# A change to a kernel

A Trainium2 kernel in Tile for eight cores. Each change is traced through the code before it is run; then its result is given, and at the end why.

## The reference

~~~python
import numpy as np
import jax
import jax.numpy as jnp
def _softmax(x, axis=-1):
    return jax.nn.softmax(x, axis=axis)
def _gelu(x):
    return jax.nn.gelu(x, approximate=True)
def _silu(x):
    return jax.nn.silu(x)
def _sigmoid(x):
    return jax.nn.sigmoid(x)
def _layernorm(x, axis=-1, eps=1e-05):
    m = jnp.mean(x, axis=axis, keepdims=True)
    v = jnp.var(x, axis=axis, keepdims=True)
    return (x - m) / jnp.sqrt(v + eps)
def _scatter_add(tgt, idx, src, axis=0):
    return tgt.at[idx].add(src)
def _segment_sum(src, seg, n):
    return jax.ops.segment_sum(src, seg, n)
kernel_name = 'mk_seq_preln_d1_jaxref_r8_d914cf'
def setup_float32(seed: int=0):
    np.random.seed(seed)
    _w = jnp.asarray
    def _L0_attn_setup():
        import jax, jax.numpy as jnp
        import numpy as np
        N_HEADS = 16
        HEAD_DIM = 64
        DIM = 128
        BATCH = 2
        SEQ = 256
        key = jax.random.key(0)
        ks = jax.random.split(key, 6)
        hd = N_HEADS * HEAD_DIM
        scale_in = 1.0 / np.sqrt(DIM)
        scale_out = 1.0 / np.sqrt(hd)
        return {'x': jax.random.normal(ks[0], (BATCH, SEQ, DIM), dtype=jnp.float32), 'Wq': jax.random.normal(ks[1], (DIM, hd), dtype=jnp.float32) * scale_in, 'Wk': jax.random.normal(ks[2], (DIM, hd), dtype=jnp.float32) * scale_in, 'Wv': jax.random.normal(ks[3], (DIM, hd), dtype=jnp.float32) * scale_in, 'Wo': jax.random.normal(ks[4], (hd, DIM), dtype=jnp.float32) * scale_out, 'bo': jnp.zeros((DIM,), dtype=jnp.float32)}
    _L0_attn_in = _L0_attn_setup()
    def _L0_ffn_setup():
        import jax, jax.numpy as jnp
        import numpy as np
        NUM_EXPERTS = 160
        TOP_K = 8
        ROUTED_SCALE = 2.5
        HIDDEN = 128
        INTER = 64
        key = jax.random.key(0)
        ks = jax.random.split(key, 7)
        B, S = (1, 256)
        return {'hidden_states': jax.random.normal(ks[0], (B, S, HIDDEN), dtype=jnp.float32), 'router_w': jax.random.normal(ks[1], (NUM_EXPERTS, HIDDEN), dtype=jnp.float32) * 0.02, 'expert_bias': jnp.zeros((NUM_EXPERTS,), dtype=jnp.float32), 'w_gate': jax.random.normal(ks[2], (NUM_EXPERTS, INTER, HIDDEN), dtype=jnp.float32) * 0.02, 'w_down': jax.random.normal(ks[3], (NUM_EXPERTS, HIDDEN, INTER), dtype=jnp.float32) * 0.02, 'w_gate_shared': jax.random.normal(ks[4], (INTER, HIDDEN), dtype=jnp.float32) * 0.02, 'w_down_shared': jax.random.normal(ks[5], (HIDDEN, INTER), dtype=jnp.float32) * 0.02}
    _L0_ffn_in = _L0_ffn_setup()
    _d = {'L0_attn_x': _L0_attn_in['x'], 'L0_attn_Wq': _L0_attn_in['Wq'], 'L0_attn_Wk': _L0_attn_in['Wk'], 'L0_attn_Wv': _L0_attn_in['Wv'], 'L0_attn_Wo': _L0_attn_in['Wo'], 'L0_attn_bo': _L0_attn_in['bo'], 'L0_ffn_router_w': _L0_ffn_in['router_w'], 'L0_ffn_expert_bias': _L0_ffn_in['expert_bias'], 'L0_ffn_w_gate': _L0_ffn_in['w_gate'], 'L0_ffn_w_down': _L0_ffn_in['w_down'], 'L0_ffn_w_gate_shared': _L0_ffn_in['w_gate_shared'], 'L0_ffn_w_down_shared': _L0_ffn_in['w_down_shared']}
    _x0 = _d['L0_attn_x']
    _d['L0_attn_x'] = jax.random.normal(jax.random.fold_in(jax.random.key(0), 1), (16, 256, 128), dtype=_x0.dtype)
    del _x0
    return _d
def reference_float32(L0_attn_x, L0_attn_Wq, L0_attn_Wk, L0_attn_Wv, L0_attn_Wo, L0_attn_bo, L0_ffn_router_w, L0_ffn_expert_bias, L0_ffn_w_gate, L0_ffn_w_down, L0_ffn_w_gate_shared, L0_ffn_w_down_shared):
    def _L0_attn_ref(x, Wq, Wk, Wv, Wo, bo):
        import jax, jax.numpy as jnp
        import numpy as np
        N_HEADS = 16
        HEAD_DIM = 64
        DIM = 128
        BATCH = 2
        SEQ = 256
        b, s, _ = x.shape
        q = (x @ Wq).reshape(b, s, N_HEADS, HEAD_DIM)
        k = (x @ Wk).reshape(b, s, N_HEADS, HEAD_DIM)
        v = (x @ Wv).reshape(b, s, N_HEADS, HEAD_DIM)
        dot = jnp.einsum('bihd,bkhd->bhik', q, k)
        w = jax.nn.softmax(dot / jnp.sqrt(jnp.float32(HEAD_DIM)), axis=-1)
        a = jnp.einsum('bhij,bjhd->bihd', w, v)
        a = a.reshape(b, s, N_HEADS * HEAD_DIM)
        return a @ Wo + bo
    def _L0_ffn_ref(hidden_states, router_w, expert_bias, w_gate, w_down, w_gate_shared, w_down_shared):
        import jax, jax.numpy as jnp
        import numpy as np
        NUM_EXPERTS = 160
        TOP_K = 8
        ROUTED_SCALE = 2.5
        HIDDEN = 128
        INTER = 64
        B, S, H = hidden_states.shape
        x = hidden_states.reshape(-1, H)
        T = x.shape[0]
        logits = x @ router_w.T + expert_bias[None, :]
        probs = jax.nn.sigmoid(logits)
        top_w, top_idx = jax.lax.top_k(probs, TOP_K)
        top_w = top_w / (jnp.sum(top_w, axis=-1, keepdims=True) + 1e-09)
        top_w = top_w * ROUTED_SCALE
        combine = jnp.zeros((T, NUM_EXPERTS), dtype=x.dtype)
        combine = combine.at[jnp.arange(T)[:, None], top_idx].set(top_w)
        h1 = jax.nn.silu(jnp.einsum('th,eih->eti', x, w_gate))
        h1w = h1 * combine.T[:, :, None]
        routed = jnp.einsum('eti,ehi->th', h1w, w_down)
        shared = jax.nn.silu(x @ w_gate_shared.T) @ w_down_shared.T
        return (routed + shared).reshape(B, S, H)
    x = L0_attn_x
    x = x + _L0_attn_ref(_layernorm(x, axis=-1), L0_attn_Wq, L0_attn_Wk, L0_attn_Wv, L0_attn_Wo, L0_attn_bo)
    x = x + _L0_ffn_ref(_layernorm(x, axis=-1), L0_ffn_router_w, L0_ffn_expert_bias, L0_ffn_w_gate, L0_ffn_w_down, L0_ffn_w_gate_shared, L0_ffn_w_down_shared)
    return x
_drawn_inputs = setup_float32
def setup_float32(seed=0):
    import zlib
    import numpy as np
    out = dict(_drawn_inputs(seed))
    spreads = {'L0_attn_bo': (0.0, 0.1), 'L0_ffn_expert_bias': (0.0, 0.578)}
    factors = {'L0_ffn_router_w': 3.685,
     'L0_ffn_w_gate': 3.522,
     'L0_ffn_w_down': 3.508,
     'L0_ffn_w_gate_shared': 3.117,
     'L0_ffn_w_down_shared': 3.07}
    for name, (base, spread) in spreads.items():
        noise = np.random.default_rng([zlib.crc32(name.encode()), seed]).standard_normal(out[name].shape)
        drawn = base * np.exp(spread * noise) if base else spread * noise
        out[name] = jnp.asarray(drawn.astype(out[name].dtype))
    for name, factor in factors.items():
        out[name] = (out[name] * factor).astype(out[name].dtype)
    return out
def setup_inputs():
    return {k: jnp.asarray(v).astype(jnp.bfloat16) for k, v in setup_float32(0).items()}
def reference(**inputs):
    out = reference_float32(**{k: v.astype(jnp.float32) for k, v in inputs.items()})
    return jax.tree.map(lambda v: v.astype(jnp.bfloat16), out)
~~~

## The kernel

This version passes the check below. Lines that stand in the diff are not repeated here, as marked.

~~~python
# ... lines 1 to 3 stand in the diff
BF = mybir.dt.bfloat16
F32 = mybir.dt.float32
# ... lines 6 to 11 stand in the diff
        "L0_attn_x": (MESH, None, None),
        "L0_ffn_w_gate": (MESH, None, None),
        "L0_ffn_w_down": (MESH, None, None),
    }
def kernel(tc, ins, outs):
    nc = tc.nc
    x_in = ins["L0_attn_x"]
    out = outs[0]
    NT, NB, H, D, E, NP = 4, 2, 16, 64, 160, 8
    groups = [list(range(8))]
    from contextlib import ExitStack
    ctx = ExitStack()
    with ctx:
# ... lines 25 to 51 stand in the diff
        rw_b = const.tile([32, 128], BF, name="rw_b")
        nc.sync.dma_start(out=rw_a[:], in_=ins["L0_ffn_router_w"][0:128, :])
        nc.sync.dma_start(out=rw_b[:], in_=ins["L0_ffn_router_w"][128:160, :])
        wo = const.tile([128, 8, 128], BF, name="wo")
        nc.sync.dma_start(out=wo[:], in_=ins["L0_attn_Wo"][:, :].rearrange("(k p) d -> p k d", p=128))
        wgs = const.tile([64, 128], BF, name="wgs")
        wds = const.tile([128, 64], BF, name="wds")
        nc.sync.dma_start(out=wgs[:], in_=ins["L0_ffn_w_gate_shared"][:, :])
        nc.sync.dma_start(out=wds[:], in_=ins["L0_ffn_w_down_shared"][:, :])
        eb_b = const.tile([128, E], BF, name="eb_b")
        nc.sync.dma_start(out=eb_b[:], in_=ins["L0_ffn_expert_bias"][:].partition_broadcast(128))
# ... lines 63 to 90 stand in the diff
                    scalar2=rs[:, i : i + 1],
# ... lines 92 to 300 stand in the diff
~~~

## The check

Each version is built for the chip and then run in the instruction-level simulator with its race detector on. The run must end, and the outputs must be finite and agree with the reference within bounds. A version can fail by a data race, a semaphore race, a deadlock, NaN or inf, wrong values, a read of memory that it has not written, or a refusal by the build. The simulator fills memory that was never written with NaN and refuses most reads of bytes that still belong to an earlier tile. Tile gives a tile its slot at its first write; tiles of one tag take their slots in the order in which the code first writes them, while other ready work may be reordered; a deadlock over slots is found when the kernel is built.

## Change 1, to the kernel above

~~~diff
--- before.py
+++ after.py
@@ -1,3 +1,4 @@
+import re
 import concourse.bass as bass
 from concourse import mybir
 from concourse.masks import make_identity
@@ -6,6 +7,23 @@
 ACTF = mybir.ActivationFunctionType
 ALU = mybir.AluOpType
 AX = mybir.AxisListType
+ORDER = """
+xT0 xTc0 xT1 q02 xTc1 k00 q02e k03 k10 k00e k03e q01 k10e k01 q01e q03 k01e q00 q03e k02 A1 k02e q00e v10 A3 E1 v10e v01 k13 wg1 v01e E3 q11
+A7 k13e wg0 wg1e q11e A4 v00 E7 wg0e wd1 wd0 v00e E4 k12 A2 wd0e B1 E2 wd1e A6 B4 N1 q12 E6 N4 A0 q13 q12e v31 E0 A5 k12e v11 q13e v31e B0
+v11e A14 N0 v20 E5 v30 v20e B3 B2 v30e N3 B6 A15 E14 N2 sw N6 T0 E15 swc A11 B7 T0e E11 B5 k11 N7 O0 k11e v21 A10 X0 v21e A13 N5 q10 E10 B11
+La0 T1 N11 E13 B14 A9 q10e B10 E9 Lb0 A12 T1e R0 E12 Rc0 A8 N14 L0 O1 Lg0 E8 N10 B9 G0 Ka0 Th0 B12 Pb0 N9 G1 U0 Kb0 B8 X1 B13 N12 C0 La1 S10
+N13 Ss0 gt0 G2 U1 C0e S20 B15 N8 U2 G3 N15 T2 U3 Lb1 gs0 G4 T2e R1 T3 U4 Rc1 G5 Sx0 T3e L1 S11 G6 U5 Lg1 O3 Ka1 U6 O2 M0 G7 X3 Ss1 X2 Th1 M1
+G8 Pb1 U7 S21 La2 D0 Sx1 D1 U8 M2 G9 La3 gt1 D2 U9 Kb1 gs1 G10 M3 C1 U10 G11 Lb3 C1e D3 U11 M4 G12 Lb2 R3 D4 M5 U12 G13 Rc3 M6 L3 R2 G14 U13
+Rc2 M7 L2 D5 U14 Lg2 D6 Lg3 M8 D7 Th2 Th3 Ka2 D8 Pb3 Pb2 M9 S13 gt2 G15 Ss3 gs2 G16 U15 M10 D9 Ka3 S12 U16 S23 D10 Sx3 G17 M11 Ss2 gt3 G18
+Kb3 U17 M12 S22 C3 gs3 U18 D11 C3e G19 M13 G20 U19 F0 D12 M14 D13 U20 Sx2 M15 G21 D14 Kb2 U21 M16 C2 M17 D15 C2e G22 D16 M18 U22 G23 M19 D17
+U23 G24 D18 U24 G25 D19 U25 G26 F1 M20 U26 G27 D20 M21 U27 G28 M22 D21 U28 G29 M23 D22 U29 M24 G30 D23 M25 U30 G31 M26 D24 U31 G32 M27 D25
+U32 G33 M28 D26 U33 G34 M29 D27 U34 G35 M30 D28 U35 D29 M31 G36 F2 M32 G37 U36 D30 D31 U37 M33 D32 M34 D33 M35 G38 G39 M36 U38 D34 D35 U39
+M37 D36 M38 D37 M39 D38 D39 F3
+"""
+ENG = dict(p.split(":") for p in """
+q00e:D k00e:A q01e:D k01e:A q02e:A k02e:A q03e:D k03e:D v00e:D v01e:D v10e:D v11e:A q10e:D k10e:A q11e:D k11e:D q12e:D k12e:D q13e:A k13e:D
+v20e:D v21e:A v30e:A v31e:D wg0e:D wd0e:D wg1e:A wd1e:D T0e:D C0e:D T1e:D C1e:D T2e:D C2e:D T3e:D C3e:D
+""".split())
 MESH = ("core_a", "core_b", "hbm")
 def input_shard_spec():
     return {
@@ -25,27 +43,25 @@
         const = ctx.enter_context(tc.tile_pool(name="const", bufs=1))
         work = ctx.enter_context(tc.tile_pool(name="work", bufs=2))
         pexp = ctx.enter_context(tc.tile_pool(name="pexp", bufs=5))
-        cbp = ctx.enter_context(tc.tile_pool(name="cbp", bufs=11))
-        moe = ctx.enter_context(tc.tile_pool(name="moe", bufs=4))
+        cbp = ctx.enter_context(tc.tile_pool(name="cbp", bufs=12))
+        moe = ctx.enter_context(tc.tile_pool(name="moe", bufs=3))
         dram = ctx.enter_context(tc.tile_pool(name="dram", bufs=1, space=bass.MemoryType.DRAM))
-        ps2 = ctx.enter_context(tc.tile_pool(name="ps2", bufs=3, space=bass.MemoryType.PSUM))
-        ps1 = ctx.enter_context(tc.tile_pool(name="ps1", bufs=2, space=bass.MemoryType.PSUM))
+        ps2 = ctx.enter_context(tc.tile_pool(name="ps2", bufs=2, space=bass.MemoryType.PSUM))
+        ps1 = ctx.enter_context(tc.tile_pool(name="ps1", bufs=4, space=bass.MemoryType.PSUM))
         x_sb = const.tile([128, NT, 128], BF, name="x_sb")
         nc.sync.dma_start(
             out=x_sb[:].rearrange("p (b t) d -> p b (t d)", b=2), in_=x_in[:, :, :].rearrange("b (p t) d -> p b (t d)", t=2)
         )
-        wg_n = const.tile([128, 10, 128], BF, name="wg_n")
-        nc.scalar.dma_start(
-            out=wg_n[:], in_=ins["L0_ffn_w_gate"][:, :, :].rearrange("(k a) i h -> (a i) k h", a=2)
-        )
-        wd_n = const.tile([128, 20, 64], BF, name="wd_n")
-        nc.sync.dma_start(out=wd_n[:], in_=ins["L0_ffn_w_down"][:, :, :].rearrange("e h i -> h e i"))
         wq = const.tile([128, 1024], BF, name="wq")
         wk = const.tile([128, 1024], BF, name="wk")
         wv = const.tile([128, 1024], BF, name="wv")
         nc.scalar.dma_start(out=wq[:], in_=ins["L0_attn_Wq"][:, :])
         nc.sync.dma_start(out=wk[:], in_=ins["L0_attn_Wk"][:, :])
         nc.scalar.dma_start(out=wv[:], in_=ins["L0_attn_Wv"][:, :])
+        wg_n = const.tile([128, 10, 128], BF, name="wg_n")
+        nc.sync.dma_start(out=wg_n[:], in_=ins["L0_ffn_w_gate"][:, :, :].rearrange("e i h -> (e i) h").rearrange("(p f) h -> p f h", f=10))
+        wd_n = const.tile([128, 20, 64], BF, name="wd_n")
+        nc.sync.dma_start(out=wd_n[:], in_=ins["L0_ffn_w_down"][:, :, :].rearrange("e h i -> h e i"))
         bo_b = const.tile([128, 128], BF, name="bo_b")
         nc.sync.dma_start(out=bo_b[:], in_=ins["L0_attn_bo"][:].partition_broadcast(128))
         rw_a = const.tile([128, 128], BF, name="rw_a")
@@ -63,28 +79,42 @@
         ident = const.tile([128, 128], BF, name="ident")
         make_identity(nc, ident[:])
         mhalf = const.tile([128, NT], F32, name="mhalf")
-        nc.vector.memset(mhalf[:], -0.5)
         warm = const.tile([128, 512], BF, name="warm")
-        nc.vector.memset(warm[:], 0.0)
-        va = const.tile([128, NT, H, 65], BF, name="va")
+        va = [[const.tile([128, 8, 65], BF, name=f"va{t}{h}") for h in range(2)] for t in range(NT)]
         wgsT = const.tile([128, 128], BF, name="wgsT")
         wdsT = const.tile([128, 128], BF, name="wdsT")
-        pwarm = ps2.tile([128, 2, 512], F32, name="pwarm", tag="two")
-        for i in range(10):
-            nc.tensor.matmul(pwarm[:, 0, :], lhsT=warm[:, 0:128], rhs=warm[:], start=True, stop=True)
-        def layernorm(src, dst, n):
-            st = work.tile([128, n, 6], F32, name="ln_st")
-            mv = work.tile([128, n, 2], F32, name="ln_mv")
+        xn = const.tile([128, NT, 128], BF, name="xn")
+        xnT = [const.tile([128, 256], BF, name=f"xnT{b}") for b in range(NB)]
+        wmine = [const.tile([128, 10, 128], BF, name=f"wmine{h}") for h in range(2)]
+        wallg = const.tile([128, 8, 1280], BF, name="wallg")
+        walld = const.tile([128, 8, 1280], BF, name="walld")
+        qT = [[const.tile([128, 2, 256], BF, name=f"qT{b}{h}") for h in range(4)] for b in range(NB)]
+        kT = [[const.tile([128, 2, 256], BF, name=f"kT{b}{h}") for h in range(4)] for b in range(NB)]
+        xb = [const.tile([128, 128], F32, name=f"xb{g}") for g in range(NT)]
+        rwT = const.tile([128, E], BF, name="rwT")
+        x1 = [const.tile([128, 128], F32, name=f"x1{g}") for g in range(NT)]
+        gs = [const.tile([128, 1], F32, name=f"gs{g}") for g in range(NT)]
+        x2T = [const.tile([128, 128], BF, name=f"x2T{g}") for g in range(NT)]
+        rcs = const.tile([128, NT, H], F32, name="rcs")
+        ob = [const.tile([128, 2, 128], BF, name=f"ob{b}") for b in range(NB)]
+        oall = [const.tile([128, 8, 256], BF, name=f"oall{b}") for b in range(NB)]
+        cbq = []
+        st = {}
+        def ln_stats(src, n):
+            stt = work.tile([128, n, 6], F32, name="ln_st", tag="ln_st")
+            mv = work.tile([128, n, 2], F32, name="ln_mv", tag="ln_mv")
             for i in range(n):
-                nc.vector.bn_stats(out=st[:, i, :], in_=src[:, i, :])
+                nc.vector.bn_stats(out=stt[:, i, :], in_=src[:, i, :])
             for i in range(n):
-                nc.vector.bn_aggr(out=mv[:, i, :], in_=st[:, i, :])
-            rs = work.tile([128, n], F32, name="ln_rs")
-            ve = work.tile([128, n], F32, name="ln_ve")
+                nc.vector.bn_aggr(out=mv[:, i, :], in_=stt[:, i, :])
+            ve = work.tile([128, n], F32, name="ln_ve", tag="ln_ve")
             nc.vector.tensor_scalar_add(ve[:], mv[:, :, 1], 1e-5)
+            rs = work.tile([128, n], F32, name="ln_rs", tag="ln_rs")
             nc.gpsimd.tensor_tensor(out=rs[:], in0=ve[:], in1=mhalf[:, 0:n], op=ALU.pow)
+            return mv, rs
+        def ln_apply(src, dst, n, mv, rs, eng=nc.vector):
             for i in range(n):
-                nc.vector.tensor_scalar(
+                eng.tensor_scalar(
                     out=dst[:, i, :],
                     in0=src[:, i, :],
                     scalar1=mv[:, i, 0:1],
@@ -92,209 +122,287 @@
                     op0=ALU.subtract,
                     op1=ALU.mult,
                 )
-        xn = const.tile([128, NT, 128], BF, name="xn")
-        layernorm(x_sb, xn, NT)
-        xnT = const.tile([128, 512], BF, name="xnT")
-        pt = ps1.tile([128, 512], BF, name="pt", tag="one")
-        for i in range(NT):
-            nc.tensor.transpose(pt[:, i * 128 : (i + 1) * 128], xn[:, i, :], ident[:])
-        nc.vector.tensor_copy(xnT[:], pt[:])
-        wmine = const.tile([128, 2, 10, 128], BF, name="wmine")
-        wflat = wmine[:].rearrange("p s k f -> p (s k) f")
-        for k0, k1 in ((0, 8), (8, 10), (10, 18), (18, 20)):
-            pw = ps1.tile([128, 8, 128], BF, name="pw", tag="one")
-            for k in range(k0, k1):
-                src = wg_n[:, k, :] if k < 10 else wd_n[:, 2 * (k - 10) : 2 * (k - 10) + 2, :].rearrange("p a i -> p (a i)")
-                nc.tensor.transpose(pw[:, k - k0, :], src, ident[:])
-            nc.scalar.copy(wflat[:, k0:k1, :], pw[:, 0 : k1 - k0, :])
-        wall = const.tile([128, 8, 2 * 10 * 128], BF, name="wall")
-        mine2 = wmine[:].rearrange("p s k f -> p (s k f)")
-        with tc.collective(replica_groups=groups, shared_outs=[wall[:]], sems=1) as cc:
-            (recv,) = cc.sems
-            inc = cc.remote_dma_broadcast_einops(wall[:], mine2, remote_sem=recv, repeat="R p f -> S p R f")
-            cc.wait_inc(recv, inc, acquire=[wall[:]])
-        def wgT(t):
-            r, k = divmod(t, 10)
-            return wall[:, r, k * 128 : (k + 1) * 128]
-        def wdT(t):
-            r, k = divmod(t, 10)
-            return wall[:, r, 1280 + k * 128 : 1280 + (k + 1) * 128]
-        qT = const.tile([128, NP, 512], BF, name="qT")
-        kT = const.tile([128, NP, 512], BF, name="kT")
-        for g in range(4):
-            for w, dst, eng in ((wq, qT, "a"), (wk, kT, "v")):
-                ps = ps2.tile([128, 2, 512], F32, name="qk", tag="two")
-                for j in range(2):
-                    p = 2 * g + j
-                    nc.tensor.matmul(ps[:, j, :], lhsT=w[:, p * 128 : (p + 1) * 128], rhs=xnT[:], start=True, stop=True)
-                if eng == "a":
-                    nc.scalar.copy(dst[:, 2 * g : 2 * g + 2, :], ps[:])
-                else:
-                    nc.vector.tensor_copy(dst[:, 2 * g : 2 * g + 2, :], ps[:])
-        nc.vector.memset(va[:, :, :, 64:65], 1.0)
-        for t in range(NT):
-            ps = ps2.tile([128, 2, 512], F32, name="vv", tag="two")
+        def evac(n, dst, src):
+            if ENG[n] == "A":
+                nc.scalar.copy(dst, src)
+            else:
+                nc.vector.tensor_copy(dst, src)
+        def xT(b):
+            pt = st["xT", b] = ps1.tile([128, 256], BF, name="pt", tag="one")
+            for i in range(2):
+                nc.tensor.transpose(pt[:, i * 128 : (i + 1) * 128], xn[:, 2 * b + i, :], ident[:])
+        def xTc(b):
+            nc.vector.tensor_copy(xnT[b][:], st.pop(("xT", b))[:])
+        def q(b, u, w=wq, key="q"):
+            ps = st[key, b, u] = ps1.tile([128, 2, 256], F32, name="qk", tag="one")
             for j in range(2):
-                nc.tensor.matmul(
-                    ps[:, j, :], lhsT=xnT[:, t * 128 : (t + 1) * 128], rhs=wv[:, j * 512 : (j + 1) * 512], start=True, stop=True
-                )
-            if t % 2 == 0:
-                nc.scalar.copy(va[:, t, :, 0:64], ps[:].rearrange("p a (h d) -> p (a h) d", d=64))
-            else:
-                nc.vector.tensor_copy(va[:, t, :, 0:64], ps[:].rearrange("p a (h d) -> p (a h) d", d=64))
-        xb = const.tile([128, NT, 128], F32, name="xb")
-        for i in range(NT):
-            nc.vector.tensor_tensor(out=xb[:, i, :], in0=x_sb[:, i, :], in1=bo_b[:], op=ALU.add)
-        rwT = const.tile([128, E], BF, name="rwT")
-        def small_weights():
+                p = 2 * u + j
+                nc.tensor.matmul(ps[:, j, :], lhsT=w[:, p * 128 : (p + 1) * 128], rhs=xnT[b][:], start=True, stop=True)
+        def k(b, u):
+            q(b, u, wk, "k")
+        def qe(b, u):
+            evac(f"q{b}{u}e", qT[b][u][:], st.pop(("q", b, u))[:])
+        def ke(b, u):
+            evac(f"k{b}{u}e", kT[b][u][:], st.pop(("k", b, u))[:])
+        def v(t, h):
+            ps = st["v", t, h] = ps1.tile([128, 512], F32, name="vv", tag="one")
+            tt = t % 2 * 128
+            nc.tensor.matmul(ps[:], lhsT=xnT[t // 2][:, tt : tt + 128], rhs=wv[:, h * 512 : (h + 1) * 512], start=True, stop=True)
+        def ve(t, h):
+            evac(f"v{t}{h}e", va[t][h][:, :, 0:64], st.pop(("v", t, h))[:].rearrange("p (h d) -> p h d", d=64))
+        def wg(h):
+            pw = st["wg", h] = ps1.tile([128, 5, 128], BF, name="pw", tag="one")
+            for i in range(5):
+                nc.tensor.transpose(pw[:, i, :], wg_n[:, 5 * h + i, :], ident[:])
+        def wd(h):
+            pw = st["wd", h] = ps1.tile([128, 5, 128], BF, name="pw", tag="one")
+            for i in range(5):
+                t = 5 * h + i
+                nc.tensor.transpose(pw[:, i, :], wd_n[:, 2 * t : 2 * t + 2, :].rearrange("p a i -> p (a i)"), ident[:])
+        def wge(h):
+            view = wmine[0][:].rearrange("p k f -> p (k f)").rearrange("p (q f) -> p f q", f=10)
+            evac(f"wg{h}e", view[:, 5 * h : 5 * h + 5, :], st.pop(("wg", h))[:])
+            gather("g")
+        def wde(h):
+            evac(f"wd{h}e", wmine[1][:, 5 * h : 5 * h + 5, :], st.pop(("wd", h))[:])
+            gather("d")
+        def gather(which):
+            st["n", which] = st.get(("n", which), 0) + 1
+            for i, (w, dst) in enumerate((("g", wallg), ("d", walld))):
+                if st.get(("n", w)) == 2 and (w == "g" or st.get(("n", "g")) == 3):
+                    st["n", w] = 3
+                    with tc.collective(replica_groups=groups, shared_outs=[dst[:]], sems=1) as cc:
+                        (recv,) = cc.sems
+                        inc = cc.remote_dma_broadcast_einops(
+                            dst[:], wmine[i][:].rearrange("p k f -> p (k f)"), remote_sem=recv, repeat="R p f -> S p R f"
+                        )
+                        cc.wait_inc(recv, inc, acquire=[dst[:]])
+        def sw():
             pr = ps1.tile([128, E], BF, name="pr", tag="one")
             nc.tensor.transpose(pr[:, 0:128], rw_a[:], ident[:])
             nc.tensor.transpose(pr[:, 128:160], rw_b[:], ident[0:32, 0:32])
-            nc.vector.tensor_copy(rwT[:], pr[:])
-            nc.vector.memset(wgsT[:], 0.0)
-            nc.vector.memset(wdsT[:], 0.0)
             pg = ps1.tile([128, 2, 128], BF, name="pg", tag="one")
             nc.tensor.transpose(pg[:, 0, 0:64], wgs[:], ident[0:64, 0:64])
             nc.tensor.transpose(pg[0:64, 1, :], wds[:], ident[:])
+            st["sw"] = pr, pg
+        def swc():
+            pr, pg = st.pop("sw")
+            nc.vector.tensor_copy(rwT[:], pr[:])
             nc.vector.tensor_copy(wgsT[:, 0:64], pg[:, 0, 0:64])
             nc.vector.tensor_copy(wdsT[0:64, :], pg[0:64, 1, :])
-        x1 = const.tile([128, NT, 128], F32, name="x1")
-        x2T = [const.tile([128, 256], BF, name=f"x2T{b}") for b in range(NB)]
-        cb = [[None] * 10 for b in range(NB)]
-        rcs = const.tile([128, NT, H], F32, name="rcs")
-        def attention(b):
-            cs = slice(b * 256, (b + 1) * 256)
-            at = work.tile([128, 2, 1024], BF, name="a_sb", tag="a_sb", bufs=1)
-            for g in range(4):
-                pT = []
+        def A(n):
+            g, u = divmod(n, 4)
+            b, it = divmod(g, 2)
+            ps = st["A", n] = ps2.tile([128, 2, 512], F32, name="s_ji", tag="two")
+            for pp in range(2):
                 for jt in range(2):
-                    ps = ps2.tile([128, 2, 512], F32, name="s_ji", tag="two")
-                    for pp in range(2):
-                        p = 2 * g + pp
-                        for o in range(2):
-                            r = slice(64 * o, 64 * o + 64)
-                            nc.tensor.matmul(
-                                ps[:, o, pp * 256 : (pp + 1) * 256],
-                                lhsT=kT[r, p, b * 256 + jt * 128 : b * 256 + jt * 128 + 128],
-                                rhs=qT[r, p, cs],
-                                start=True,
-                                stop=True,
-                            )
-                    e = pexp.tile([128, 2, 512], BF, name="pT", tag="pT")
-                    nc.scalar.activation(e[:], ps[:], ACTF.Exp, scale=0.125)
-                    pT.append(e)
-                for it in range(2):
-                    po = ps1.tile([128, 4, 65], F32, name="po", tag="one")
-                    for c in range(4):
-                        pp, o = divmod(c, 2)
-                        h = 4 * g + c
-                        for jt in range(2):
-                            nc.tensor.matmul(
-                                po[:, c, :],
-                                lhsT=pT[jt][:, o, pp * 256 + it * 128 : pp * 256 + it * 128 + 128],
-                                rhs=va[:, 2 * b + jt, h, :],
-                                start=(jt == 0),
-                                stop=(jt == 1),
-                            )
-                    rc = rcs[:, 2 * b + it, 4 * g : 4 * g + 4].unsqueeze(2)
-                    nc.vector.reciprocal(rc, po[:, :, 64:65])
-                    nc.vector.tensor_tensor(
-                        out=at[:, it, g * 256 : (g + 1) * 256].rearrange("p (c d) -> p c d", d=64),
-                        in0=po[:, :, 0:64],
-                        in1=rc.to_broadcast([128, 4, 64]),
-                        op=ALU.mult,
+                    for o in range(2):
+                        r = slice(64 * o, 64 * o + 64)
+                        c0 = (2 * pp + jt) * 128
+                        nc.tensor.matmul(
+                            ps[:, o, c0 : c0 + 128],
+                            lhsT=kT[b][u][r, pp, jt * 128 : jt * 128 + 128],
+                            rhs=qT[b][u][r, pp, it * 128 : it * 128 + 128],
+                            start=True,
+                            stop=True,
+                        )
+        def E_(n):
+            e = st["E", n] = pexp.tile([128, 2, 512], BF, name="pT", tag="pT")
+            nc.scalar.activation(e[:], st.pop(("A", n))[:], ACTF.Exp, scale=0.125)
+        def B(n):
+            g, u = divmod(n, 4)
+            b, it = divmod(g, 2)
+            e = st.pop(("E", n))
+            po = st["B", n] = ps1.tile([128, 4, 65], F32, name="po", tag="one")
+            for c in range(4):
+                pp, o = divmod(c, 2)
+                h = 4 * u + c
+                for jt in range(2):
+                    c0 = (2 * pp + jt) * 128
+                    nc.tensor.matmul(
+                        po[:, c, :],
+                        lhsT=e[:, o, c0 : c0 + 128],
+                        rhs=va[2 * b + jt][h // 8][:, h % 8, :],
+                        start=(jt == 0),
+                        stop=(jt == 1),
                     )
-            for it in range(2):
-                aT = work.tile([128, 8, 128], BF, name="aT", tag="aT")
-                pa = ps1.tile([128, 8, 128], BF, name="pa", tag="one")
-                for k in range(8):
-                    nc.tensor.transpose(pa[:, k, :], at[:, it, k * 128 : (k + 1) * 128], ident[:])
-                nc.vector.tensor_copy(aT[:], pa[:])
-                pw_ = ps1.tile([128, 128], F32, name="pwo", tag="one")
-                for k in range(8):
-                    nc.tensor.matmul(pw_[:], lhsT=aT[:, k, :], rhs=wo[:, k, :], start=(k == 0), stop=(k == 7))
-                nc.vector.tensor_tensor(out=x1[:, 2 * b + it, :], in0=pw_[:], in1=xb[:, 2 * b + it, :], op=ALU.add)
-        def router(b):
-            x2 = work.tile([128, 2, 128], BF, name="x2", tag="x2", bufs=2)
-            layernorm(x1[:, 2 * b : 2 * b + 2, :], x2, 2)
-            pt2 = ps1.tile([128, 256], BF, name="pt2", tag="one")
-            for it in range(2):
-                nc.tensor.transpose(pt2[:, it * 128 : (it + 1) * 128], x2[:, it, :], ident[:])
-            nc.vector.tensor_copy(x2T[b][:], pt2[:])
-            pl = ps1.tile([128, 2, E], F32, name="pl", tag="one")
-            for it in range(2):
-                nc.tensor.matmul(pl[:, it, :], lhsT=x2T[b][:, it * 128 : (it + 1) * 128], rhs=rwT[:], start=True, stop=True)
-            lg = work.tile([128, 2, E], F32, name="lg", tag="lg")
-            nc.vector.tensor_tensor(out=lg[:], in0=pl[:], in1=eb_b[:].unsqueeze(1).to_broadcast([128, 2, E]), op=ALU.add)
-            pb = work.tile([128, 2, E], F32, name="pb", tag="pb")
-            nc.scalar.activation(pb[:], lg[:], ACTF.Tanh, scale=0.5)
-            nc.vector.tensor_scalar(out=pb[:], in0=pb[:], scalar1=0.5, scalar2=0.5, op0=ALU.mult, op1=ALU.add)
-            t8 = work.tile([128, 2, 8], F32, name="t8", tag="t8")
-            rep = work.tile([128, 2, E], F32, name="rep", tag="rep")
-            for it in range(2):
-                nc.vector.max(out=t8[:, it, :], in_=pb[:, it, :])
-                nc.vector.match_replace(out=rep[:, it, :], in_to_replace=t8[:, it, :], in_values=pb[:, it, :], imm_value=-1.0)
-            ssum = work.tile([128, 2], F32, name="ssum", tag="ssum")
-            nc.vector.tensor_reduce(out=ssum[:], in_=t8[:], op=ALU.add, axis=AX.X)
-            nc.vector.tensor_scalar(out=ssum[:], in0=ssum[:], scalar1=1e-9, scalar2=0.4, op0=ALU.add, op1=ALU.mult)
-            nc.vector.reciprocal(ssum[:], ssum[:])
-            nc.vector.scalar_tensor_tensor(out=rep[:], in0=rep[:], scalar=0.0, in1=pb[:], op0=ALU.is_lt, op1=ALU.mult)
-            cw = work.tile([128, 2, E], BF, name="cw", tag="cw")
-            nc.vector.tensor_tensor(out=cw[:], in0=rep[:], in1=ssum[:].unsqueeze(2).to_broadcast([128, 2, E]), op=ALU.mult)
-            pc = ps1.tile([80, 2, 256], BF, name="pc", tag="one")
-            for it in range(2):
-                for a in range(2):
-                    nc.tensor.transpose(
-                        pc[:, a, it * 128 : (it + 1) * 128], cw[:, it, :].rearrange("p (k a) -> p a k", a=2)[:, a, :], ident[:]
-                    )
-            cT = work.tile([80, 2, 256], BF, name="cT", tag="cT", bufs=2)
-            nc.vector.tensor_copy(cT[:], pc[:])
-            cd = dram.tile([2, 80, 256], BF, name=f"cd{b}")
-            nc.sync.dma_start(out=cd[:, :, :].rearrange("a k t -> k a t"), in_=cT[:])
-            for q in range(10):
-                cbt = cbp.tile([128, 8, 256], BF, name="cbt", tag="cbt")
-                src = cd[:, q * 8 : (q + 1) * 8, :].rearrange("a k t -> a (k t)").unsqueeze(1).to_broadcast([2, 64, 2048])
+        def N(n):
+            g, u = divmod(n, 4)
+            if ("at", g) not in st:
+                st["at", g] = work.tile([128, 1024], BF, name="a_sb", tag="a_sb", bufs=4)
+            po = st.pop(("B", n))
+            rc = rcs[:, g, 4 * u : 4 * u + 4].unsqueeze(2)
+            nc.vector.reciprocal(rc, po[:, :, 64:65])
+            nc.vector.tensor_tensor(
+                out=st["at", g][:, u * 256 : (u + 1) * 256].rearrange("p (c d) -> p c d", d=64),
+                in0=po[:, :, 0:64],
+                in1=rc.to_broadcast([128, 4, 64]),
+                op=ALU.mult,
+            )
+        def T(g):
+            pa = st["T", g] = ps1.tile([128, 8, 128], BF, name="pa", tag="one")
+            at = st.pop(("at", g))
+            for i in range(8):
+                nc.tensor.transpose(pa[:, i, :], at[:, i * 128 : (i + 1) * 128], ident[:])
+        def Te(g):
+            st["aT", g] = work.tile([128, 8, 128], BF, name="aT", tag="aT")
+            evac(f"T{g}e", st["aT", g][:], st.pop(("T", g))[:])
+        def O(g):
+            aT = st.pop(("aT", g))
+            pw_ = st["O", g] = ps1.tile([128, 128], F32, name="pwo", tag="one")
+            for i in range(8):
+                nc.tensor.matmul(pw_[:], lhsT=aT[:, i, :], rhs=wo[:, i, :], start=(i == 0), stop=(i == 7))
+        def X(g):
+            nc.vector.tensor_tensor(out=x1[g][:], in0=st.pop(("O", g))[:], in1=xb[g][:], op=ALU.add)
+        def La(g):
+            st["ln", g] = ln_stats(x1[g][:].unsqueeze(1), 1)
+        def Lb(g):
+            x2 = st["x2", g] = work.tile([128, 1, 128], BF, name="x2", tag="x2")
+            ln_apply(x1[g][:].unsqueeze(1), x2, 1, *st.pop(("ln", g)))
+        def R(g):
+            pt = st["R", g] = ps1.tile([128, 128], BF, name="pt2", tag="one")
+            nc.tensor.transpose(pt[:], st.pop(("x2", g))[:, 0, :], ident[:])
+        def Rc(g):
+            nc.vector.tensor_copy(x2T[g][:], st.pop(("R", g))[:])
+        def L(g):
+            pl = st["L", g] = ps1.tile([128, E], F32, name="pl", tag="one")
+            nc.tensor.matmul(pl[:], lhsT=x2T[g][:], rhs=rwT[:], start=True, stop=True)
+        def Lg(g):
+            lg = st["lg", g] = work.tile([128, E], F32, name="lg", tag="lg")
+            nc.vector.tensor_tensor(out=lg[:], in0=st.pop(("L", g))[:], in1=eb_b[:], op=ALU.add)
+        def Th(g):
+            th = st["th", g] = work.tile([128, E], F32, name="th", tag="th")
+            nc.scalar.activation(th[:], st["lg", g][:], ACTF.Tanh, scale=0.5)
+        def Pb(g):
+            pb = st["pb", g] = work.tile([128, E], F32, name="pb", tag="pb")
+            nc.scalar.activation(pb[:], st.pop(("th", g))[:], ACTF.Copy, scale=0.5, bias=0.5)
+        def Ka(g):
+            lg = st["lg", g]
+            t8 = st["t8", g] = work.tile([128, 8], F32, name="t8", tag="t8")
+            nc.vector.max(out=t8[:], in_=lg[:])
+            rep = st["rep", g] = work.tile([128, E], F32, name="rep", tag="rep")
+            nc.vector.match_replace(out=rep[:], in_to_replace=t8[:], in_values=lg[:], imm_value=-3.0e38)
+        def Kb(g):
+            cw = st["cw", g] = work.tile([128, 8, 20], BF, name="cw", tag="cw")
+            rep, pb = st.pop(("rep", g)), st.pop(("pb", g))
+            for a in range(2):
+                nc.vector.scalar_tensor_tensor(
+                    out=cw[:].rearrange("p k (q a) -> p q k a", a=2)[:, :, :, a],
+                    in0=rep[:].rearrange("p (q k a) -> p q k a", k=8, a=2)[:, :, :, a],
+                    scalar=-2.9e38,
+                    in1=pb[:].rearrange("p (q k a) -> p q k a", k=8, a=2)[:, :, :, a],
+                    op0=ALU.is_lt,
+                    op1=ALU.mult,
+                )
+        def gt(g):
+            t = st["gt", g] = work.tile([128, 8], F32, name="gtt", tag="gtt")
+            nc.scalar.activation(t[:], st["t8", g][:], ACTF.Tanh, scale=0.5)
+        def gs_(g):
+            t = st.pop(("gt", g))
+            nc.vector.tensor_scalar(out=t[:], in0=t[:], scalar1=0.5, scalar2=0.5, op0=ALU.mult, op1=ALU.add)
+            nc.vector.tensor_reduce(out=gs[g][:], in_=t[:], op=ALU.add, axis=AX.X)
+            nc.vector.tensor_scalar(out=gs[g][:], in0=gs[g][:], scalar1=1e-9, scalar2=0.4, op0=ALU.add, op1=ALU.mult)
+            nc.vector.reciprocal(gs[g][:], gs[g][:])
+        def C(g):
+            cw = st.pop(("cw", g))
+            pc = st["C", g] = ps1.tile([20, 8, 128], BF, name="pc", tag="one")
+            for i in range(8):
+                nc.tensor.transpose(pc[:, i, :], cw[:, i, :], ident[:])
+        def Ce(g):
+            crow = work.tile([20, 8, 128], BF, name="crow", tag="crow")
+            evac(f"C{g}e", crow[:], st.pop(("C", g))[:])
+            pos["pend"] += [(crow, qq) for qq in range(10)]
+            spread()
+        def spread():
+            while pos["pend"] and len(cbq) - pos["m"] < 12:
+                crow, qq = pos["pend"].pop(0)
+                cbt = cbp.tile([128, 8, 128], BF, name="cbt", tag="cbt")
+                src = crow[2 * qq : 2 * qq + 2, :, :].rearrange("a k t -> a (k t)").unsqueeze(1).to_broadcast([2, 64, 1024])
                 nc.sync.dma_start(out=cbt[:].rearrange("p k t -> p (k t)"), in_=src)
-                cb[b][q] = cbt
-        ob = const.tile([128, NT, 128], BF, name="ob")
-        oall = const.tile([128, NB, 8, 256], BF, name="oall")
-        def moe_layer(b):
-            acc = ps1.tile([128, 2, 128], F32, name="acc", tag="one")
-            chunks = [[80]] + [list(range(c, c + 4)) for c in range(0, 80, 4)]
-            for ci, ch in enumerate(chunks):
-                n = len(ch)
-                z = ps2.tile([128, 4, 256], F32, name="z", tag="two")
-                for j, t in enumerate(ch):
-                    nc.tensor.matmul(z[:, j, :], lhsT=(wgT(t) if t < 80 else wgsT[:]), rhs=x2T[b][:], start=True, stop=True)
-                s = moe.tile([128, 4, 256], BF, name="s", tag="s")
-                nc.scalar.activation(s[:, 0:n, :], z[:, 0:n, :], ACTF.Silu)
-                if ch[0] < 80:
-                    hw = moe.tile([128, 4, 256], BF, name="hw", tag="hw")
-                    nc.vector.tensor_tensor(out=hw[:], in0=s[:], in1=cb[b][ch[0] // 8][:, ch[0] % 8 : ch[0] % 8 + 4, :], op=ALU.mult)
-                else:
-                    hw = s
-                for j, t in enumerate(ch):
-                    for it in range(2):
-                        nc.tensor.matmul(
-                            acc[:, it, :],
-                            lhsT=hw[:, j, it * 128 : (it + 1) * 128],
-                            rhs=(wdT(t) if t < 80 else wdsT[:]),
-                            start=(t == 80 and it == 0),
-                            stop=(t == 79 and it == 1),
-                        )
-            nc.vector.tensor_tensor(out=ob[:, 2 * b : 2 * b + 2, :], in0=acc[:], in1=x1[:, 2 * b : 2 * b + 2, :], op=ALU.add)
-            with tc.collective(replica_groups=groups, shared_outs=[oall[:, b]], sems=1) as cc:
+                cbq.append(cbt)
+        def S1(g):
+            z = st["S1", g] = ps1.tile([128, 128], F32, name="zs", tag="one")
+            nc.tensor.matmul(z[:], lhsT=wgsT[:], rhs=x2T[g][:], start=True, stop=True)
+        def Ss(g):
+            s = st["ss", g] = moe.tile([128, 128], BF, name="ss", tag="ss", bufs=2)
+            nc.scalar.activation(s[:], st.pop(("S1", g))[:], ACTF.Silu)
+        def S2(g):
+            ph = st["S2", g] = ps1.tile([128, 128], F32, name="ph", tag="one")
+            nc.tensor.matmul(ph[:], lhsT=st.pop(("ss", g))[:], rhs=wdsT[:], start=True, stop=True)
+        def Sx(g):
+            nc.vector.tensor_tensor(out=x1[g][:], in0=st.pop(("S2", g))[:], in1=x1[g][:], op=ALU.add)
+        def G(i):
+            g, c = divmod(i, 10)
+            z = st["z", i] = ps2.tile([128, 8, 128], F32, name="z", tag="two")
+            for j in range(8):
+                r, kk = divmod(8 * c + j, 10)
+                nc.tensor.matmul(z[:, j, :], lhsT=wallg[:, r, kk * 128 : (kk + 1) * 128], rhs=x2T[g][:], start=True, stop=True)
+        def U(i):
+            s = st["s", i] = moe.tile([128, 8, 128], BF, name="s", tag="s", bufs=12)
+            nc.scalar.activation(s[:], st.pop(("z", i))[:], ACTF.Silu)
+        def M(i):
+            hw = st["hw", i] = moe.tile([128, 8, 128], BF, name="hw", tag="hw")
+            nc.vector.tensor_tensor(out=hw[:], in0=st.pop(("s", i))[:], in1=cbq[i][:], op=ALU.mult)
+            pos["m"] = i + 1
+            spread()
+        def D_(i):
+            g, c = divmod(i, 10)
+            if c == 0:
+                st["acc", g] = ps1.tile([128, 128], F32, name="acc", tag="one")
+            hw = st.pop(("hw", i))
+            for j in range(8):
+                r, kk = divmod(8 * c + j, 10)
+                nc.tensor.matmul(
+                    st["acc", g][:],
+                    lhsT=hw[:, j, :],
+                    rhs=walld[:, r, kk * 128 : (kk + 1) * 128],
+                    start=(c == 0 and j == 0),
+                    stop=(c == 9 and j == 7),
+                )
+        def F(g):
+            b, it = divmod(g, 2)
+            nc.vector.scalar_tensor_tensor(
+                out=ob[b][:, it, :], in0=st.pop(("acc", g))[:], scalar=gs[g][:], in1=x1[g][:], op0=ALU.mult, op1=ALU.add
+            )
+            if it == 0:
+                return
+            with tc.collective(replica_groups=groups, shared_outs=[oall[b][:]], sems=1) as cc:
                 (recv,) = cc.sems
                 inc = cc.remote_dma_broadcast_einops(
-                    oall[:, b], ob[:, 2 * b : 2 * b + 2, :].rearrange("p a f -> p (a f)"), remote_sem=recv, repeat="R p f -> S p R f"
+                    oall[b][:], ob[b][:].rearrange("p a f -> p (a f)"), remote_sem=recv, repeat="R p f -> S p R f"
                 )
-                cc.wait_inc(recv, inc, acquire=[oall[:, b]])
+                cc.wait_inc(recv, inc, acquire=[oall[b][:]])
             dst = out[:, :, :].rearrange("(r b) (p t) d -> b p r (t d)", b=2, t=2)[b]
-            nc.sync.dma_start(out=dst, in_=oall[:, b])
-        attention(0)
-        small_weights()
-        router(0)
-        attention(1)
-        router(1)
-        moe_layer(0)
-        moe_layer(1)
+            nc.sync.dma_start(out=dst, in_=oall[b][:])
+        pos = {"m": 0, "pend": []}
+        stage = {
+            "xT": xT, "xTc": xTc, "q": q, "k": k, "v": v, "qe": qe, "ke": ke, "ve": ve, "wg": wg, "wd": wd, "wge": wge, "wde": wde,
+            "sw": sw, "swc": swc, "A": A, "E": E_, "B": B, "N": N, "T": T, "Te": Te, "O": O, "X": X, "La": La, "Lb": Lb, "R": R,
+            "Rc": Rc, "L": L, "Lg": Lg, "Th": Th, "Pb": Pb, "Ka": Ka, "Kb": Kb, "gt": gt, "gs": gs_, "C": C, "Ce": Ce, "S1": S1,
+            "Ss": Ss, "S2": S2, "Sx": Sx, "G": G, "U": U, "M": M, "D": D_, "F": F,
+        }
+        def run(name):
+            m = re.fullmatch(r"(S[12]|[A-Za-z]+)(\d*)(e?)", name)
+            fn, num, tail = m.groups()
+            args = [int(c) for c in num] if fn in ("q", "k", "v") else [int(num)] if num else []
+            stage[fn + tail](*args)
+        EN = mybir.EngineType
+        with tc.manual_schedule(engines={EN.PE, EN.Activation, EN.DVE}):
+            V, S = nc.vector.tensor_copy, nc.scalar.copy
+            nc.vector.memset(mhalf[:], -0.5)
+            nc.vector.memset(warm[:], 0.0)
+            for t in range(NT):
+                for h in range(2):
+                    nc.vector.memset(va[t][h][:, :, 64:65], 1.0)
+            nc.vector.memset(wgsT[:], 0.0)
+            nc.vector.memset(wdsT[:], 0.0)
+            pwarm = ps2.tile([128, 2, 512], F32, name="pwarm", tag="two")
+            for i in range(9):
+                nc.tensor.matmul(pwarm[:, 0, :], lhsT=warm[:, 0:128], rhs=warm[:], start=True, stop=True)
+            ln = [ln_stats(x_sb[:, 2 * b : 2 * b + 2, :], 2) for b in range(2)]
+            for b in range(2):
+                ln_apply(x_sb[:, 2 * b : 2 * b + 2, :], xn[:, 2 * b : 2 * b + 2, :], 2, *ln[b])
+            for i in range(NT):
+                nc.gpsimd.tensor_tensor(out=xb[i][:], in0=x_sb[:, i, :], in1=bo_b[:], op=ALU.add)
+            for name in ORDER.split():
+                run(name)
~~~

### Trace

**Step 1. The hunks in order.**
- `import re`, the `ORDER` string and the `ENG` table are new. They fix the stage sequence and the evacuation engines.
- Pools: `cbp` 11 to 12, `moe` 4 to 3, `ps2` 3 to 2 (two banks each), `ps1` 2 to 4.
- `wg_n` loads as `"p f h"` with f=10, so row `10p+f` lies in `[p, f]`.
- Tiles split: `va`, `xnT`, `qT`, `kT`, `x1`, `x2T`, `ob`, `oall`, and `wall` into `wallg` and `walld`.
- Layernorm splits into `ln_stats` and `ln_apply`.
- All compute becomes stages keyed in `st`. The router ranks logits, the DRAM bounce `cd` is replaced by SBUF `crow`, and the gates live in one flat list, `cbq`.
- `tc.manual_schedule` runs the stages in `ORDER`.

**Step 2. PSUM space and slots of tag "two".** `ps2` takes 2×2 banks and `ps1` takes 4, which makes 8 of 8. Tag "two" is opened by A and G and closed by E and U. First trips: `A1 … A3 E1 … E3` holds at most two. In the middle, `A10 … A13 … E10` holds two. At the changeover, `A12 … E12 … A8 … E8 … G0 … G1 U0` has A8 closed by E8 before G0. At the end, `U38 … U39` closes both remaining tiles. It never needs a third slot.

**Step 3. Slots of tag "one".** Could a long-lived tile starve the four slots? Opening: `xT1 q02` is 2, `k03 k10` gives 3, and `q00e` reaches 0. Middle: `v01 k13 wg1` is 3; `sw` opens two beside B6, so 3, and `T0` after `N6` is 3 again. Around `B8 X1 B13 N12 C0 La1 S10` the live tiles are B8, B13, C0 and S1(0): four. `N13` and `Ss0` then free two. Late: at `D9 Ka3 S12 U16 S23 D10` acc0, S12, S23 and acc1 make four, and `Sx3` follows. `S22 C3` makes four with acc0 and acc1, then `C3e` frees one. Four is never exceeded.

**Step 4. SBUF rings.** pT (5): at `E0` the live set is 3, 7, 2, 6, 0, which is five, and `B0` precedes `E5`. At `E8` it is 15, 13, 9, 12, 8, again five, with `B9` next. hw (3): `M5 M6 … M7` precede `D5`, giving three; `M16 M17 D15` and `M30 D28` also give three. `mv`: `La2`, `La3`, then `Lb3`, `Lb2` fits two buffers. `crow` (2): at `C3e`, `pos["m"]` is 13, and both earlier tiles have been fully spread, so a slot comes free. These rings close.

**Step 5. Space.** Constants come to about 105,000 bytes, with `wallg` and `walld` 40,960 of them. pexp is 10,240, cbp 24,576, moe about 31,200 and work about 23,000. The total is about 194,000 bytes against the roughly 208 KiB that the Trainium skill gives as usable on its SBUF page, so it fits with margin.

**Step 6. Gate weight layout.** Transposing `wg_n[:, f, :]` puts rows `10q+f` on column q. `view` is `"p (q f) -> p f q"`, so the value lands in flat column `10q+f`, the row number `e*64+i`. Tile kk then holds experts 2kk and 2kk+1 as before. `gather("g")` fires at `wg0e`, the second of the pair, and `gather("d")` fires at `wd1e`.

**Step 7. Attention data.** In `A`, o selects both the partition half and the bank `ps[:, o, …]`, so the two row tiles write different banks. The Trainium skill's PSUM page says that different row tiles cannot access the same bank at the same time, and here they do not. Producers precede reads: `A1` follows `q01e` and `k01e`; `A13` follows `k11e` and `q11e`; `B3` needs `va[1][1]`, written by `v11e`; `B11` needs `v21e` and `v31e`. `T0` follows N0 to N3, and `T3` follows N12 to N15. In `B`, each column group finishes both jt before the next opens, so a cleared written-bit costs nothing.

**Step 8. Router.** Ranking by logits gives the sigmoid's order, and `(tanh(l/2)+1)/2` is the sigmoid. `cw` is `[k, (q a)]`; C transposes it so `crow[2q+a, k, t]` holds expert 16q+2k+a. In `spread`, chunk qq gives partition half a the gate of expert `2*(8qq+k)+a`, matching tile `8c+j` in G and D. The layout inside one token tile is right. The scale `gs[g]` is applied in F, and the shared part is added to x1 unscaled by `Sx`, before its F each time.

**Step 9. Which token tile owns `cbq[i]`?** `Ce(g)` does `pos["pend"] += [(crow, qq) for qq in range(10)]`, carrying no g. `spread` pops from the front and does `cbq.append(cbt)`. `M(i)` reads `cbq[i]`, while `G(i)` and `D_(i)` take `g, c = divmod(i, 10)`. This is right only if Ce runs in the order 0, 1, 2, 3. In `ORDER`: `C0e`, then `C1e`, then `S22 C3 gs3 U18 D11 C3e`, and later `C2 M17 D15 C2e`. The order is 0, 1, 3, 2.

By hand: `C0e` appends cbq[0..9]. `C1e` comes after M3 with m=4, so `len(cbq) - 4 < 12` lets it append 10 to 15, and the M calls drain the rest. At `C3e`, m=13; cbq[20] to cbq[24] are made from group 3's `crow`, and M13 onward appends up to 29, also from group 3. `C2e` queues group 2, and its chunks become cbq[30..39].

`M20` therefore multiplies Silu of `G20`, computed from `x2T[2]`, by group 3's gates. `M30` multiplies group 3's activations by group 2's gates. Could `C3e` nevertheless be handed group 2's data? No: `C(3)` pops `st["cw", 3]`, written by `Kb3`, so the crossing is real.

**Step 10. Does another line undo the crossing?** `F(2)` scales by `gs[2]` and adds `x1[2]`, and `F(3)` likewise uses its own, so neither is swapped. Every token of tiles 2 and 3 gets another token's expert choice. That is one of two batch rows on every core, half the output. The values stay finite, and every `cbt` read is written by its DMA. The scaled-up expert weights make the routed part a clear share of the output.

**Step 11. Remaining places.** `run`'s regex splits `S10` into S1 and 0, and `Ss0` into Ss and 0, as intended. `xb` on GpSimd reads only SBUF. `Copy` with immediate bias 0.5 is an ordinary affine activation. `oall` for batch row 1 is sent only at `F3`, after F2 has written its half of `ob[1]`. How `manual_schedule` treats its queues is not shown, but each read above follows its write in the list.

**Step 12. Weighing.** Slots, space and producers close on the printed lines. The crossed gates of step 9 occur on every schedule, because Python fixes `cbq` while building. The forecast is a run that ends with finite outputs which disagree with the reference in the second batch row of each core. The remaining doubt is whether the bounds are loose enough to let the swapped gates through.

Verdict before the run: it gives wrong values (chance of passing: 6 in 100).

### Result

The version gave wrong values.

~~~text
AssertionError: relative error 1.972571e-01 > 2e-2
assert 0.197257076985039 < 0.02
~~~

## Trying a fix

Step 9 found this fault: the relative error 0.197 against 2e-2 fits the crossed gates, since `C3e` precedes `C2e` and `pos["pend"]` carries no token tile. The repair must queue the rows of `crow` in token-tile order, because `M(i)` takes `cbq[i]` by position.

~~~diff
--- before.py
+++ after.py
@@ -312,5 +312,9 @@
             crow = work.tile([20, 8, 128], BF, name="crow", tag="crow")
             evac(f"C{g}e", crow[:], st.pop(("C", g))[:])
-            pos["pend"] += [(crow, qq) for qq in range(10)]
+            st["crow", g] = crow
+            while ("crow", pos["c"]) in st:
+                row = st.pop(("crow", pos["c"]))
+                pos["pend"] += [(row, qq) for qq in range(10)]
+                pos["c"] += 1
             spread()
         def spread():
@@ -375,5 +379,5 @@
             dst = out[:, :, :].rearrange("(r b) (p t) d -> b p r (t d)", b=2, t=2)[b]
             nc.sync.dma_start(out=dst, in_=oall[b][:])
-        pos = {"m": 0, "pend": []}
+        pos = {"m": 0, "pend": [], "c": 0}
         stage = {
             "xT": xT, "xTc": xTc, "q": q, "k": k, "v": v, "qe": qe, "ke": ke, "ve": ve, "wg": wg, "wd": wd, "wge": wge, "wde": wde,
~~~

At `C3e` the row waits in `st`; at `C2e`, with m=18, `cbq[20]` to `cbq[29]` come from group 2, and group 3 follows from `M18` on. `M20` comes later, so no index is missing. Both `crow` buffers suffice, as all ten chunks of group 1 are queued by m=8. The gate ring stays within its 12 slots. The risk left is a second numeric fault beneath the first. Chance of passing: 91 in 100.

The patched version passed the check.

The run confirms that the crossed order was the only fault this check showed; the patched version was not run on a chip. The patch cures the fault and leaves `ORDER` alone. It gives up the early spreading of group 3: no gate tile is made from `C3e` until `C2e`. Another place to mend is `ORDER`, with `C2e` before `C3e`, which would also need a recount of the PSUM slots; no run tested that.

## Why change 1 failed

The rule is in the printed code: `M(i)` multiplies by `cbq[i]` and `G(i)` takes token tile `i // 10`, so list position i must hold gate chunk `i % 10` of token tile `i // 10`.

The earlier kernel stored `cb[b][q] = cbt`, keyed by batch row, so the order in which the rows were produced could not change the pairing. The wrong tile is chosen in Python while building, so a chip would compute the same wrong output.

The trace in hindsight. The forecast was right, and step 9 decided it. Recounted, its numbers hold, as do step 3's peak of four slots, step 4's five pT tiles and three hw tiles, and step 5's total of about 194,000 bytes.

Step 2 leaves out `pwarm`, which also opens tag "two"; it ends after its nine matmuls, so the count of two stands. Step 1 says that all compute becomes stages, but the memsets, the warm-up matmuls, the first layernorm and the additions into `xb` run before the loop over `ORDER`; the verdict does not rest on this.

The failure settles step 12's doubt about loose bounds. Step 11 left the queues of `manual_schedule` open; the verdict did not rest on them. The patched version passed the check with the scales, the layouts and the `ORDER` of the change as they were, which agrees with steps 6, 8 and 10.

To carry over. When per-group results move from keyed storage to one first-in, first-out list indexed by position, compare the order in which a hand-written schedule runs the producers with the order in which the consumers index the list.
